# A change to a kernel

A Trainium2 kernel in raw Bass. Each change is traced through the code before it is run; then its result is given, and at the end why.

## The inputs

From the reference program:

~~~python
kernel_name = 'mk_prb_d1_jaxref_r4_78d7f6'
_drawn_inputs = setup_inputs
def setup_inputs(seed: int=0):
    np.random.seed(seed)
    _w = jnp.asarray
    def _L0_attn_setup():
        import jax, jax.numpy as jnp
        import numpy as np
        D_MODEL = 256
        D_STATE = 16
        D_CONV = 4
        EXPAND = 2
        D_INNER = D_MODEL * EXPAND
        B_SZ = 2
        SEQ = 1024
        key = jax.random.key(seed)
        ks = jax.random.split(key, 11)
        rn = lambda i, shape, scale=1.0: jax.random.normal(ks[i], shape, jnp.float32) * scale
        return {'x': rn(0, (B_SZ, SEQ, D_MODEL)), 'W_in': rn(1, (D_MODEL, D_INNER), D_MODEL ** (-0.5)), 'b_in': rn(2, (D_INNER,), 0.01), 'conv_w': rn(3, (D_INNER, 1, D_CONV), 0.1), 'conv_b': rn(4, (D_INNER,), 0.01), 'A': rn(5, (D_STATE, D_STATE), 0.1), 'Bp': rn(6, (D_STATE,)), 'Cp': rn(7, (D_STATE,)), 'Dp': rn(8, (1,)), 'W_out': rn(9, (D_INNER, D_MODEL), D_INNER ** (-0.5)), 'b_out': rn(10, (D_MODEL,), 0.01)}
    _L0_attn_in = _L0_attn_setup()
    def _L0_ffn_setup():
        import jax, jax.numpy as jnp
        import numpy as np
        NUM_HEADS = 16
        TOP_K = 2
        key = jax.random.key(seed)
        ks = jax.random.split(key, 5)
        B, S, D, E = (4, 512, 256, 8)
        scale = 0.02
        return {'x': jax.random.normal(ks[0], (B, S, D), dtype=jnp.float32), 'W_qkv': jax.random.normal(ks[1], (D, 3 * D), dtype=jnp.float32) * scale, 'b_qkv': jnp.zeros((3 * D,), dtype=jnp.float32), 'W_gate': jax.random.normal(ks[2], (D, E), dtype=jnp.float32) * scale, 'b_gate': jnp.zeros((E,), dtype=jnp.float32), 'W_experts': jax.random.normal(ks[3], (E, D, D), dtype=jnp.float32) * scale, 'b_experts': jnp.zeros((E, D), dtype=jnp.float32)}
    _L0_ffn_in = _L0_ffn_setup()
    _d = {'L0_attn_x': _L0_attn_in['x'], 'L0_attn_W_in': _L0_attn_in['W_in'], 'L0_attn_b_in': _L0_attn_in['b_in'], 'L0_attn_conv_w': _L0_attn_in['conv_w'], 'L0_attn_conv_b': _L0_attn_in['conv_b'], 'L0_attn_A': _L0_attn_in['A'], 'L0_attn_Bp': _L0_attn_in['Bp'], 'L0_attn_Cp': _L0_attn_in['Cp'], 'L0_attn_Dp': _L0_attn_in['Dp'], 'L0_attn_W_out': _L0_attn_in['W_out'], 'L0_attn_b_out': _L0_attn_in['b_out'], 'L0_ffn_W_qkv': _L0_ffn_in['W_qkv'], 'L0_ffn_b_qkv': _L0_ffn_in['b_qkv'], 'L0_ffn_W_gate': _L0_ffn_in['W_gate'], 'L0_ffn_b_gate': _L0_ffn_in['b_gate'], 'L0_ffn_W_experts': _L0_ffn_in['W_experts'], 'L0_ffn_b_experts': _L0_ffn_in['b_experts']}
    _x0 = _d['L0_attn_x']
    _d['L0_attn_x'] = jax.random.normal(jax.random.fold_in(jax.random.key(seed), 1), (8, 512, 256), dtype=_x0.dtype)
    del _x0
    return _d
def setup_inputs(seed=0):
    import zlib
    import numpy as np
    out = dict(_drawn_inputs(seed))
    spreads = {'L0_ffn_b_qkv': (0.0, 0.1),
     'L0_ffn_b_gate': (0.0, 0.273),
     'L0_ffn_b_experts': (0.0, 0.361)}
    factors = {'L0_attn_b_in': 8.0, 'L0_attn_b_out': 6.082, 'L0_ffn_W_qkv': 4.433}
    for name, (base, spread) in spreads.items():
        noise = np.random.default_rng([zlib.crc32(name.encode()), seed]).standard_normal(out[name].shape)
        drawn = base * np.exp(spread * noise) if base else spread * noise
        out[name] = jnp.asarray(drawn.astype(out[name].dtype))
    for name, factor in factors.items():
        out[name] = (out[name] * factor).astype(out[name].dtype)
    return out
~~~

## The kernel

This version passes the check below. Parts that the changes do not touch are left out, as marked.

~~~python
from collections import namedtuple
from contextlib import ExitStack
import concourse.bass as bass
from concourse import mybir
F32 = mybir.dt.float32
F32R = mybir.dt.float32r
I32 = mybir.dt.int32
ALU = mybir.AluOpType
ACT = mybir.ActivationFunctionType
AX = mybir.AxisListType
NB = 8
NG = 4 * NB
STEPS = 8 * NG
LAG = 11
END = STEPS + LAG + 7
NP = 3
NM = 2
NPAIR = NB // 2
NT = 23
NTILES = NPAIR * NT
BLOCKS = (1, 1, 1, 2)
W_QK, W_VG, W_E0, W_E1, W_IN, W_OUT, W_E2, W_E3 = range(8)
# ... lines 23 to 38 left out
def plan():
# ... lines 40 to 132 left out
    units, n, item, uses, frees, held = {}, 0, 0, [0] * 3, [0] * 3, [None] * 3
    used, free = [-9] * 3, [-9] * 3
    for t, row in steps.items():
        units[t] = []
        for k, (kind, b, i) in enumerate(row):
# ... lines 138 to 143 left out
            if kind == "E":
                free[bank] = u.read + 1
            elif kind == "Z":
                free[bank] = END if i == 0 else t
                if i == 1:
                    free[units[t][-1].bank] = t
            item += 2 * (kind == "O")
            held[bank] = u
            units[t].append(u)
# ... lines 153 to 159 stand in the diff
        ("y1", "DVE", 9, 5), ("k1", "DVE", 9, 5), ("t", "POOL", 10, 5), ("c", "POOL", 10, 5), ("h0", "POOL", 10, 5),
        ("h1", "POOL", 10, 5), ("l", "DVE", 11, 6)]
ON = {name: on for name, on, _, _ in GATE}
TILES = [(2 * (n // NT) + 1, n % NT) for n in range(NTILES)]
def tile(kind, n):
    return UNIT[kind, *TILES[n]]
def ranked(p):
    return UNIT["R", 2 * p + 1, 0].read
def gate_at(t, engine):
    for b in range(NB):
        for name, on, *late in GATE:
            if on == engine and UNIT["V", b, 3].t + 1 + late[b == NB - 1] == t:
                yield b, name
def early(t):
    return AT[t - 1][-1:] if t - 1 in AT else []
def late(t):
# ... lines 176 to 191 stand in the diff
            return ctx.enter_context(nc.sbuf_tensor(name, shape, dt))
        def sem(name):
            return ctx.enter_context(nc.semaphore(name))
        def F(ap):
            return ap.bitcast(F32)
# ... lines 197 to 199 left out
        TB = ctx.enter_context(nc.psum_tensor("TB", [128, 2, 512], F32))
        qst = sb("qst", [128, 3, 2, 512], F32R)
        kst = sb("kst", [128, 3, 2, 512], F32R)
# ... lines 203 to 217 left out
        qkh = sb("qkh", [128, 2, 512], F32R)
        qkl = sb("qkl", [128, 2, 512], F32R)
# ... lines 220 to 232 left out
        V = sb("V", [128, 2, 4, 16, 17])
        acc = sb("acc", [128, 3, 4, 256])
# ... lines 235 to 237 left out
        ys = sb("ys", [128, 2, 512])
# ... lines 239 to 262 left out
        ysb = sb("ysb", [128, 3, 256])
# ... lines 264 to 271 left out
        ex = sb("ex", [1, 2, NT])
        exi = sb("exi", [1, NT], I32)
        k128 = sb("k128", [128, 8])
        lower = sb("lower", [128, 8, 8])
        nth = sb("nth", [1, NT])
# ... lines 277 to 283 stand in the diff
        braw = tiny[32:42, 2, 0:256]
        bhi = halves[32:42, 0, :]
        blo = halves[32:42, 1, :]
        srs = th[0:5, :]
        am = ot[0:16, 128:160].rearrange("p (a c) -> p a c", a=2)
# ... lines 289 to 295 stand in the diff
        xln = xl[:, :].rearrange("p (a c) -> p a c", a=4)
        zh = xh[:, :].rearrange("p (a c) -> p a c", a=2)
        zl = xl[:, :].rearrange("p (a c) -> p a c", a=2)
        s_w = [sem(f"w_in{i}") for i in range(8)]
        s_c = [sem(f"const_in{i}") for i in range(8)]
# ... lines 301 to 316 stand in the diff
        s_free = [sem(f"bank_free{i}") for i in range(3)]
        s_hi = [sem(f"w_hi{i}") for i in range(8)]
        s_ex, s_mh, s_ot = sem("exp_done"), sem("max_hi"), sem("ot_copied")
        s_xgh = sem("x_rows_hi")
        s_xTh, s_V, s_qkh, s_zh = sem("xT_hi"), sem("V_copied"), sem("qk_hi"), sem("z_hi")
        s_th, s_yh, s_xh, s_mc = sem("tanh_done"), sem("y_hi"), sem("x_hi"), sem("mt_filled")
        s_pm0, s_Rh, s_bh = sem("decay_done"), sem("R_hi"), sem("b_hi")
        s_lo = [sem(f"w_lo{i}") for i in range(8)]
        s_init = sem("vector_init")
        s_mx = sem("max_done")
        s_bn, s_ag, s_ve, s_xn = sem("bn_done"), sem("aggr_done"), sem("var_done"), sem("xn_done")
        s_cv, s_y, s_rc = sem("conv_taps"), sem("y_done"), sem("recip_done")
        s_pos = sem("places")
        s_kv, s_kp, s_Rl = sem("krylov_copied"), sem("kernel_row"), sem("R_lo")
        s_bw, s_bl = sem("bias_products"), sem("b_lo")
        s_tri, s_num = sem("rank_consts"), sem("numbers")
        s_id, s_pc, s_pad, s_rs = sem("identity"), sem("pool_consts"), sem("pads"), sem("rstd_done")
        s_hp, s_wr = sem("half_power"), sem("ranks")
        s_xl, s_yl, s_mt, s_ad = sem("x_lo"), sem("y_lo"), sem("mt_added"), sem("att_added")
        s_gate = {"DVE": sem("gate_vector"), "POOL": sem("gate_pool"), "ACT": sem("gate_scalar")}
        def kp_rows(w):
            return w.rearrange("(k p) n -> p k n", p=128)
        stages = [
            (Pt[:, 0, :, :], wqk, wqkh[:, :, :], wqkl[:, :, :], 1.0),
            (Pt[:, 1, :, :].rearrange("p a c -> p (a c)")[:, 0:528].rearrange("p (k n) -> p k n", k=2), wvg,
             wvh[:, :, :], wvl[:, :, :], 1.0),
            (Bt[:, 0:2, :], wexp[:, 0:512], weh[:, :, 0:512], wel[:, :, 0:512], 1.0),
            (Bt[:, 2:4, :], wexp[:, 512:1024], weh[:, :, 512:1024], wel[:, :, 512:1024], 1.0),
            (Pt[:, 2, :, :], win, winh[:, :, :], winl[:, :, :], 1.0),
            (raw4[:, :, :], wout, wouth[:, :, :], woutl[:, :, :], 0.5),
            (raw2[:, :, :], wexp[:, 1024:1536], weh[:, :, 1024:1536], wel[:, :, 1024:1536], 1.0),
            (raw3[:, :, :], wexp[:, 1536:2048], weh[:, :, 1536:2048], wel[:, :, 1536:2048], 1.0),
# ... lines 349 to 355 stand in the diff
        def full(kind, b, i):
            u = UNIT[kind, b, i]
            return s_full[u.bank], u.use
        def freed(kind, b, i):
            u = UNIT[kind, b, i]
            return s_free[u.bank], u.frees
        def bank_read(u):
            return (s_mc, u.item + 2) if u.kind == "O" else (s_free[u.bank], u.frees)
# ... lines 364 to 370 stand in the diff
            return s_x[b % 3], 16 * (b // 3 if b % 3 == 0 else b // 3 + 1)
        PLACES = ("more", "tiles", "prior", "first", "rank", "mine", "place", "placei", "end", "over", "expert", "last",
                  "exi")
        def placed(p, name):
            return s_pos, len(PLACES) * p + PLACES.index(name) + 1
        def picks(b, k):
# ... lines 377 to 398 stand in the diff
            which = []
            def three(P, pairs, start=True, stop=True):
# ... lines 401 to 406 left out
            def unit(u):
# ... lines 408 to 410 left out
                if u.kind == "X":
                    e.wait_ge(s_mx, 8 * i + 8)
                    if i == 0:
                        e.wait_ge(s_init, 5)
# ... lines 415 to 434 left out
                elif u.kind == "Q":
                    half, w = divmod(i, 2)
# ... lines 437 to 480 left out
                elif u.kind == "M":
                    n = NT * (b // 2) + i
                    e.wait_ge(*freed("E", b, i))
# ... lines 484 to 494 left out
                elif u.kind == "O":
                    half, a2 = divmod(i, 2)
                    if a2 == 0:
                        e.wait_ge(s_yl, 4 * b + 2 * half + 2)
                        if half == 0:
                            e.wait_ge(*freed("C", b, 0))
                            if b == 0:
                                e.wait_ge(s_be, 48)
                                e.wait_ge(s_lo[W_OUT], 4)
                    for a in (2 * a2, 2 * a2 + 1):
                        o = P[:, 256 * (a % 2):256 * (a % 2) + 256]
                        ts = slice(128 * a, 128 * a + 128)
                        if half == 0:
                            e.matmul(o, cT[:, ts], be[:, :], start=True, stop=False)
                        ins = three(o, [((yh[:, 2 * half + k, ts], yl[:, 2 * half + k, ts]),
# ... lines 510 to 516 stand in the diff
                elif u.kind == "B":
                    if i == 0:
# ... lines 519 to 536 left out
            def score(t):
                g, a, jj = t // 8, t % 8 // 2, t % 2
                if t:
# ... lines 540 to 547 stand in the diff
                                   start=True, stop=True)
                ins.then_inc(s_S, 1)
            def turned(t):
# ... lines 551 to 553 left out
                else:
                    e.wait_ge(s_kp, 1)
# ... lines 556 to 562 left out
            def values(m):
                g, a = m // 4, m % 4
                e.wait_ge(s_ex, 2 * m + 2)
                if a == 0:
                    if g:
                        e.wait_ge(s_ot, g)
                    else:
                        e.wait_ge(s_init, 1)
# ... lines 571 to 573 left out
                for j in range(4):
                    ins = e.matmul(OB[32 * j:32 * j + 17, :], V[:, g // 4 % 2, a, 4 * (g % 4) + j, :],
                                   Pt[:, (2 * m + j % 2) % NP, j // 2, :], start=(a == 0), stop=(a == 3))
                ins.then_inc(s_PV, 1)
            def idle_turns(n):
                for _ in range(n):
# ... lines 580 to 589 stand in the diff
                if LAG <= t < STEPS + LAG:
                    turned(t - LAG)
# ... lines 592 to 594 left out
                for u in AT[t]:
                    unit(u)
# ... lines 597 to 608 stand in the diff
                stg, src, hi, lo, sc = stages[w]
                e.wait_ge(s_w[w], 16)
                e.activation(hi, stg, ACT.Copy, scale=sc).then_inc(s_hi[w], 1)
            def mt_copy(item, P):
                if item >= NM:
                    e.wait_ge(s_mt, item - NM + 1)
                return e.copy(mt[:, item % NM, :], P)
            def unit(u):
# ... lines 617 to 620 left out
                if u.kind == "X":
                    if i:
                        e.wait_ge(*max_rows(i - 1))
                    e.copy(mh[:, :], P[0:16, 0:128]).then_inc(s_mh, 1)
                elif u.kind == "T":
                    e.copy(xTh[:, i, :], P[:, :]).then_inc(s_xTh, 1)
                elif u.kind == "V":
                    if b >= 2 and i == 0:
                        e.wait_ge(s_PV, 16 * (b - 1))
                    e.copy(V[:, b % 2, i, :, 0:16], P[:, 0:256].rearrange("p (h d) -> p h d", h=16)).then_inc(s_V, 1)
                elif u.kind == "Q":
                    half, w = divmod(i, 2)
                    g = 4 * b + 2 * half
                    if w == 0:
# ... lines 635 to 641 stand in the diff
                    e.activation(qkh[:, w, :], P[:, :], ACT.Identity, bias=bq[:, m:m + 1]).then_inc(s_qkh, 1)
                elif u.kind == "Z":
                    e.wait_ge(*full("Z", b, 0))
                    for f in range(2):
                        e.copy(zh[:, f, :], FB[UNIT["Z", b, f].bank][:, :]).then_inc(s_zh, 1)
                elif u.kind == "Y":
# ... lines 648 to 650 left out
                    e.copy(uc[:, :], P[:, :]).then_inc(s_free[u.bank], 1)
                elif u.kind == "C":
                    if b:
                        e.wait_ge(*full("O", b - 1, 1))
                    e.copy(cT[:, :], P[0:72, :]).then_inc(s_free[u.bank], 1)
                elif u.kind == "E":
                    n = NT * (b // 2) + i
                    if n >= 2:
                        e.wait_ge(*full("M", *TILES[n - 2]))
                    e.copy(xgh[:, n % 2, :], P[:, 0:256]).then_inc(s_xgh, 1)
# ... lines 661 to 669 stand in the diff
                    for k in range(2):
                        mt_copy(u.item + k, P[:, 256 * k:256 * k + 256]).then_inc(s_mc, 1)
                elif u.kind == "B":
# ... lines 673 to 675 left out
                    e.copy(Bt[:, i, :], P[:, :]).then_inc(s_free[u.bank], 1)
            def tanh(b, d):
# ... lines 678 to 683 left out
                e.activation(th[:, :], ys[:, d % 2, :], ACT.Tanh, scale=0.5).then_inc(s_th, 1)
            def y_hi(b, d):
                e.wait_ge(s_y, 4 * b + d + 1)
                if b:
                    e.wait_ge(*full("O", b - 1, d // 2 * 2 + 1))
                elif d == 0:
                    e.wait_ge(*full("B", 0, 3))
                    e.wait_ge(s_lo[W_E2], 1)
                    e.wait_ge(s_lo[W_E3], 1)
                e.copy(yh[:, d, :], th[:, :]).then_inc(s_yh, 1)
            def x_hi(b, a):
# ... lines 695 to 697 left out
                e.copy(xhn[:, a, :], xn[:, a, :]).then_inc(s_xh, 1)
            def krylov(s):
                P = TB[:, s % 2, :]
                m = 1 << s
                e.wait_ge(s_kx, s + 1)
                if s < 8:
                    e.copy(Pm[:, (s + 1) % 2, :], P[0:16, 256:288]).then_inc(s_kv, 1)
                e.copy(V0[:, m:2 * m], P[0:16, 0:m]).then_inc(s_kv, 1)
            def at_start(t):
# ... lines 707 to 713 stand in the diff
                elif t == 4:
                    split(W_IN)
                elif t == 3:
                    split(W_E2)
                elif t == 5:
                    split(W_E3)
                elif t == 8:
                    e.wait_ge(s_br, 48)
                    e.copy(bhi, braw).then_inc(s_bh, 1)
# ... lines 723 to 726 left out
            e.dma_start(stages[W_QK][0], kp_rows(wqk)).then_inc(s_w[W_QK], 16)
            for i in (C_CP, C_DP):
                e.dma_start(*small[i]).then_inc(s_c[i], 16)
            e.dma_start(stages[W_VG][0], kp_rows(wvg)).then_inc(s_w[W_VG], 16)
            e.wait_ge(s_c[C_A], 16)
# ... lines 732 to 738 stand in the diff
                for u in early(t):
                    unit(u)
                T = t - LAG
                if 0 <= T < STEPS:
                    e.wait_ge(s_ST, T + 1)
                    if T >= NP:
                        e.wait_ge(s_PV, (T - NP) // 2 + 1)
                    else:
                        e.wait_ge(s_lo[(W_QK, W_VG, W_IN)[T]], 1)
                    e.activation(Pt[:, T % NP, :, :], TB[:, :, :], ACT.Exp, scale=0.25).then_inc(s_ex, 1)
                g, rest = divmod(t - LAG - 8, 8)
                if rest == 0 and 0 <= g < NG:
# ... lines 751 to 753 left out
                    else:
                        e.wait_ge(*full("G", 0, 0))
                        e.wait_ge(s_kr, 1)
# ... lines 757 to 759 left out
                    e.copy(ot[:, :], OB[:, :]).then_inc(s_ot, 1)
                for u in late(t):
                    unit(u)
                    if t == -1:
                        if (u.kind, u.i) == ("T", 1):
# ... lines 765 to 774 stand in the diff
                                         bias=dpc[:, :]).then_inc(s_kp, 1)
# ... lines 776 to 779 left out
                for b in range(NB):
# ... lines 781 to 787 left out
        def _(e):
            def split(w):
                stg, src, hi, lo, sc = stages[w]
# ... lines 791 to 795 left out
                else:
                    e.tensor_tensor(lo, stg, F(hi), ALU.subtract).then_inc(s_lo[w], 1)
# ... lines 798 to 817 left out
            def unit(u):
# ... lines 819 to 835 left out
                elif u.kind == "Q":
                    half, w = divmod(i, 2)
# ... lines 838 to 923 left out
            def gate(b, name):
# ... lines 925 to 929 left out
                src = 2 if name in ("x0", "q0") else 0
# ... lines 931 to 991 left out
            def at_start(t):
# ... lines 993 to 997 left out
                elif t == 2:
                    e.wait_ge(s_Rh, 1)
                    e.tensor_tensor(Rl[:, :], Rraw, F(Rh[:, :]), ALU.subtract).then_inc(s_Rl, 1)
                elif t == 4:
                    split(W_IN)
                elif t == 8:
                    e.wait_ge(s_bh, 1)
                    e.tensor_tensor(blo, braw, F(bhi), ALU.subtract).then_inc(s_bl, 1)
# ... lines 1006 to 1013 left out
            e.memset(OB[:, :], 0.0).then_inc(s_init, 1)
            e.memset(F(cst[:, :, :]), 0.0).then_inc(s_init, 1)
            e.memset(F(be[:, :]), 0.0).then_inc(s_init, 1)
            e.wait_ge(s_init, 2)
            e.memset(F(cst[:, :, 0:28]), 1.0).then_inc(s_init, 1)
# ... lines 1019 to 1032 stand in the diff
                    if t == tile("E", n).read + 1:
                        rows_lo(n)
                for u in early(t):
                    unit(u)
                for u in late(t):
                    unit(u)
                    if t == -1 and (u.kind, u.i) == ("T", 1):
# ... lines 1040 to 1058 left out
        def _(e):
# ... lines 1060 to 1080 left out
            def gate(b, name):
# ... lines 1082 to 1107 left out
                else:
                    if b == 0:
                        e.wait_ge(s_init, 4)
# ... lines 1111 to 1113 left out
            def split(w):
                stg, src, hi, lo, sc = stages[w]
                e.wait_ge(s_hi[w], 1)
                e.tensor_tensor(lo, stg, F(hi), ALU.subtract).then_inc(s_lo[w], 1)
            def unit(u):
                if u.kind == "O":
                    for k in range(2):
# ... lines 1121 to 1141 stand in the diff
                                         None).then_inc(s_sc, 16)
            def gather(n):
                p, j = divmod(n, NT)
                if j == 0:
                    e.wait_ge(s_sid, 16 * (p + 1))
                    e.wait_ge(s_xs, 16 * (2 * p + 2))
                if n >= 3:
# ... lines 1149 to 1170 stand in the diff
            e.affine_select(out=ident[:, :], in_=ident[:, :], compare_op=ALU.not_equal, fill=1.0, base=0,
                            pattern=[[-1, 128]], channel_multiplier=1).then_inc(s_id, 1)
            e.wait_ge(s_id, 2)
            e.memset(kp, 0.0).then_inc(s_id, 1)
            e.wait_ge(s_id, 3)
            for h in range(2):
                e.memset(F(kst[64 * h + 32:64 * h + 64, 0, :, :]), -1.0).then_inc(s_pad, 1)
# ... lines 1178 to 1182 left out
            for r in (1, 2):
                for h in range(2):
                    e.memset(F(kst[64 * h + 32:64 * h + 64, r, :, :]), -1.0).then_inc(s_pad, 1)
# ... lines 1186 to 1188 left out
            e.memset(V[:, :, :, :, 16:17], 1.0).then_inc(s_pc, 1)
# ... lines 1190 to 1193 left out
            e.wait_ge(s_tri, 3)
            e.affine_select(out=upper[:, :], in_=upper[:, :], compare_op=ALU.is_gt, fill=0.0, base=0, pattern=[[1, 128]],
# ... lines 1196 to 1215 stand in the diff
                        e.wait_ge(s_xh, 4 * b + a + 1)
                        e.tensor_tensor(xln[:, a, :], xn[:, a, :], F(xhn[:, a, :]), ALU.subtract).then_inc(s_xl, 1)
                for g in range(NG):
                    if t == UNIT["P", g // 4, g].read + 1:
# ... lines 1220 to 1231 left out
                for b, d in y_read(t - 7):
# ... lines 1233 to 1236 left out
                    e.tensor_tensor(yl[:, d, :], th[:, :], F(yh[:, d, :]), ALU.subtract).then_inc(s_yl, 1)
                for p in range(NPAIR):
# ... lines 1239 to 1241 left out
                        if t == ranked(p) + 2 + k // BLOCKS[p]:
                            scatter(p, k)
# ... lines 1244 to 1252 stand in the diff
                e.dma_start(*small[c]).then_inc(s_c[c], 16)
            def load_w(w):
                e.dma_start(stages[w][0], kp_rows(stages[w][1])).then_inc(s_w[w], 16)
            def load_x(b):
                e.dma_start(acc[:, b % 3, :, :], x[b].rearrange("(a p) d -> p a d", p=128)).then_inc(s_x[b % 3], 16)
            def stack(g):
                for h in range(2):
                    half_stack(e, g, h, s_st[g % 3])
            def max_row(g):
                e.wait_ge(*freed("X", g // 4, g))
                for h in range(2):
                    for k, m in enumerate((mh, ml)):
                        row = slice(64 * h + 48 + k, 64 * h + 49 + k)
                        e.dma_start(F(qst[row, g % 3, :, :]), F(m[8 * h:8 * h + 8, :])).then_inc(s_mr[g % 3], 16)
            for a in range(4):
                e.dma_start(acc[:, 0, a, :], x[0, 128 * a:128 * a + 128, :]).then_inc(s_x0[a], 16)
            for i in (C_BQ, C_BG, C_CW):
                load_const(i)
            load_w(W_E0)
            load_w(W_E1)
            e.dma_start(bwr[0:4, :], cwt).then_inc(s_bt, 16)
            e.dma_start(bwr[4:5, :], cb).then_inc(s_bt, 16)
# ... lines 1275 to 1288 stand in the diff
                if t == 3:
                    e.wait_ge(*freed("G", 0, 0))
                    e.wait_ge(s_kr, 1)
                    for k, shift in enumerate((0, 1, 2, 3, 3)):
                        e.dma_start(srs[k:k + 1, :], srow[:, shift:shift + 512]).then_inc(s_srs, 16)
                if t == 10:
                    e.wait_ge(s_bl, 1)
                    e.wait_ge(s_init, 3)
                    for part, src in ((slice(0, 10), bhi), (slice(10, 20), blo), (slice(20, 28), bhi[0:8, :])):
                        e.dma_start(F(be[part, :]), F(src)).then_inc(s_be, 16)
# ... lines 1299 to 1301 left out
                for b in range(NB):
                    if t == max(LN[b] + 5, 1 + b):
# ... lines 1304 to 1319 stand in the diff
                        e.wait_ge(s_sc, 256 * (p + 1))
                        e.dma_start(sid[:, p % 2, :, :],
                                    tab[128 * NT * p:128 * NT * p + 128 * NT, :].rearrange("(j p) w -> p j w", p=128)
                                    ).then_inc(s_sid, 16)
def kernel(**inputs):
# ... lines 1325 to 1333 left out
    lay = {
# ... lines 1335 to 1352 left out
        "wexp": t["L0_ffn_W_experts"].transpose(1, 0, 2).reshape(256, 2048),
        "bexp": t["L0_ffn_b_experts"],
    }
    nc = _bacc.Bacc("TRN2", target_bir_lowering=False, num_devices=1)
    arrays, args = {}, []
    for name, a in lay.items():
        a = _np.ascontiguousarray(a)
# ... lines 1360 to 1369 stand in the diff
~~~

## The check

Each version is built for the chip and then run in the instruction-level simulator with its race detector on. The run must end, and the outputs must be finite and agree with the reference within bounds. A version can fail by a data race, a semaphore race, a deadlock, NaN or inf, wrong values, a read of memory that it has not written, or a refusal by the build. The simulator fills memory that was never written with NaN and refuses most reads of bytes that still belong to an earlier tile. The race detector takes semaphore waits and drains, with what follows from them, as order. Queue order serves between TensorE's matmuls and transposes, except in the row-tile case below; on another engine it does not order a compute instruction's write after an earlier compute instruction's read, whatever the distance. It also counts as data races, when nothing orders them, two engines on one PSUM bank and 32-partition quadrant, reads included; two matmuls from different row tiles of one tiling mode into one bank and quadrant; and two Pool instructions in which different Q7 cores both read or both write the same 16 partitions, the cores being counted from each operand's start partition. A wait on an engine's compute instruction covers its earlier compute instructions. Most reads of SBUF or PSUM bytes last written under another tensor's name are refused, padding included.

## Change 1, to the kernel above

~~~diff
--- before.py
+++ after.py
@@ -153,7 +153,7 @@
     return units, xh, ln
 AT, XH, LN = plan()
 UNIT = {(u.kind, u.b, u.i): u for units in AT.values() for u in units}
-KRYLOV = {("T", 1): (6, 7), ("Q", 0): (8,)}
+KRYLOV = {("T", 1): (2, 3), ("Q", 0): (4,), ("Q", 1): (5,), ("V", 0): (6,), ("V", 1): (7,), ("V", 2): (8,)}
 GATE = [("m", "DVE", 0, 0), ("s", "POOL", 1, 0), ("e", "ACT", 2, 1), ("z", "DVE", 3, 2), ("r", "DVE", 3, 2),
         ("g", "POOL", 4, 2), ("x0", "DVE", 5, 3), ("q0", "DVE", 5, 3), ("w0", "POOL", 6, 3), ("y0", "DVE", 7, 4),
         ("k0", "DVE", 7, 4), ("d", "DVE", 7, 4), ("x1", "DVE", 7, 4), ("q1", "DVE", 7, 4), ("w1", "POOL", 8, 4),
@@ -176,16 +176,14 @@
     return AT[t][:-1] if t in AT else []
 def store_at(b):
     return max(UNIT["P", b, 4 * b + 3].read + 2, UNIT["O", b, 3].read + 3)
-def sums_at(t):
-    return [("S", b) for b in range(NB) if store_at(b) == t] + [("M", n) for n in range(NTILES)
-                                                                if tile("M", n).read + 2 == t]
-SUMS = {what: k + 1 for k, what in enumerate(w for t in range(END + 2) for w in sums_at(t))}
+def add_at(b, c):
+    return max([tile("M", NT * (b // 2) + NT - 1).read + 3] + [store_at(n) + 1 for n in (b, b ^ 1)]) + c
 def gate_count(b, name):
     mine = [n for n, on, _, _ in GATE if on == ON[name]]
     return b * len(mine) + mine.index(name) + 1
 def y_read(t):
     return [(u.b, u.i) for u in early(t) + late(t) if u.kind == "Y"]
-def program(nc, x, wqk, bqk, wvg, bv, bg, win, bin_, cw, cwt, cb, A, AT_, Bp, Cp, Dp, wout, bout, wexp, bexp, out, kd, rd, xs, tab):
+def program(nc, x, wqk, bqk, wvg, bv, bg, win, bin_, cw, cwt, cb, A, AT_, Bp, Cp, Dp, wout, bout, wexp, bexp, out, xs, tab, yb):
     ctx = ExitStack()
     with ctx:
         def sb(name, shape, dt=F32):
@@ -277,7 +275,7 @@
         sid = sb("sid", [128, 2, NT, 4], I32)
         idg = sb("idg", [128, 8, 2, 4], I32)
         cpc = sb("cpc", [16, 1])
-        dpc = sb("dpc", [1, 1])
+        dpc = sb("dpc", [128, 1])
         srow = tiny[0:1, 0:2, :].rearrange("p a c -> p (a c)")
         bwr = tiny[0:5, 2, :]
         binr = tiny[0:4, 3, :]
@@ -289,7 +287,7 @@
         Pm = ot[0:16, 192:256].rearrange("p (a c) -> p a c", a=2)
         V0 = th[0:16, :]
         W1 = ot[:, 0:192]
-        kp = ys[0:1, :, :].rearrange("p a c -> p (a c)")[:, 0:768]
+        kp = ysb[:, :, :].rearrange("p n c -> p (n c)")
         Rraw = ys[:, :, :].rearrange("p a c -> p (a c)")[:, 0:640]
         onesf = ot[:, 0:1]
         xhn = xh[:, :].rearrange("p (a c) -> p a c", a=4)
@@ -301,16 +299,17 @@
         s_x0 = [sem(f"x0_in{i}") for i in range(4)]
         s_x = [sem(f"x_in{i}") for i in range(3)]
         s_st = [sem(f"stack_in{i}") for i in range(3)]
-        s_st0 = sem("first_stack_in")
+        s_st0 = [sem(f"first_stack_in{i}") for i in range(2)]
         s_mr = [sem(f"max_rows_in{i}") for i in range(3)]
-        s_kd, s_rd, s_rr = sem("kd_out"), sem("rd_out"), sem("rraw_in")
+        s_rr = [sem(f"rraw_in{i}") for i in range(2)]
         s_bt, s_srs = sem("bias_rows_in"), sem("step_rows_in")
         s_br, s_be = sem("bias_raw_in"), sem("be_in")
-        s_xs, s_zero, s_tin = sem("x_rows_out"), sem("out_zeroed"), sem("places_out")
+        s_xs, s_tin, s_out = sem("x_rows_out"), sem("places_out"), sem("stored")
         s_sid = sem("places_in")
         s_sc = sem("places_scattered")
         s_xg = [sem(f"x_rows_in{i}") for i in range(3)]
-        s_sum = sem("summed")
+        s_ys = [sem(f"y_rows_out{i}") for i in range(3)]
+        s_sum = [sem(f"summed{b}") for b in range(NB)]
         s_S, s_ST, s_PV = sem("S_done"), sem("ST_done"), sem("PV_done")
         s_full = [sem(f"bank_full{i}") for i in range(3)]
         s_kx, s_kr = sem("krylov_mm"), sem("response_mm")
@@ -349,7 +348,7 @@
         ]
         small = [
             (am[:, 0, :], A), (am[:, 1, :], AT_), (V0[:, 0:1], Bp.rearrange("(p o) -> p o", o=1)),
-            (cpc[:, :], Cp.rearrange("(p o) -> p o", o=1)), (dpc[:, :], Dp.rearrange("(p o) -> p o", o=1)),
+            (cpc[:, :], Cp.rearrange("(p o) -> p o", o=1)), (dpc[:, :], bass.AP(Dp.tensor, 0, [[0, 128], [1, 1]])),
             (bq[:, :], bqk), (bgb[:, :], bg), (cwc[:, :, :], cw),
         ]
         C_A, C_AT, C_BP, C_CP, C_DP, C_BQ, C_BG, C_CW = range(8)
@@ -364,7 +363,7 @@
         def gate_done(b, name):
             return s_gate[ON[name]], gate_count(b, name)
         def stacked(g):
-            return s_st[g % 3], 192 * (g // 3 + 1) - 96 * (g % 3 == 0)
+            return s_st[g % 3], 192 * (g // 3 + 1) - 96 * (g % 3 < 2)
         def max_rows(g):
             return s_mr[g % 3], 64 * (g // 3 + 1)
         def x_loaded(b):
@@ -377,22 +376,27 @@
             return pick[:, 4 * (b % 2):4 * (b % 2) + 4, k, :]
         def gates(b, k):
             return idg[:, 4 * (b % 2):4 * (b % 2) + 4, k, 2].bitcast(F32)
-        def summed(what):
-            return s_sum, 16 * SUMS[what]
+        def sent(n):
+            return s_ys[n % 3], 16 * (n // 3 + 1)
         def half_stack(e, g, h, s):
             r, p = g % 3, 64 * (g % 2) + 32 * h
             b, half = g // 4, g % 4 // 2
-            for i in (0, 1):
-                e.wait_ge(*freed("Q", b, 2 * half + i))
             if g >= 3:
                 e.wait_ge(s_ST, 8 * (g - 2))
             else:
                 e.wait_ge(s_pad, 2 * g + 2)
             src = slice(p, p + 32)
-            for k, (q_part, k_part) in enumerate(((qkh, qkh), (qkh, qkl), (qkl, qkh))):
-                dst = slice(64 * h + 16 * k, 64 * h + 16 * k + 16)
-                e.dma_start(F(qst[dst, r, :, :]), F(q_part[src, 0, :])).then_inc(s, 16)
-                e.dma_start(F(kst[dst, r, :, :]), F(k_part[src, 1, :])).then_inc(s, 16)
+            for w, stack, low in ((0, qst, 2), (1, kst, 1)):
+                e.wait_ge(s_qkh, 4 * b + 2 * half + w + 1)
+                for k in [n for n in range(3) if n != low] + [low]:
+                    if k == low:
+                        e.wait_ge(*freed("Q", b, 2 * half + w))
+                    dst = slice(64 * h + 16 * k, 64 * h + 16 * k + 16)
+                    e.dma_start(F(stack[dst, r, :, :]), F((qkl if k == low else qkh)[src, w, :])).then_inc(s, 16)
+        def shifted_rows(e, k, s):
+            src = kp[16 * k:16 * k + 1, :]
+            e.dma_start(Rraw[16 * k:16 * k + 16, :],
+                        bass.AP(src.tensor, src.offset + 128 - 16 * k, [[src.ap[0][0], 1], [-1, 16], [1, 640]])).then_inc(s, 16)
         block = ctx.enter_context(nc.Block())
         @block.tensor
         def _(e):
@@ -510,7 +514,8 @@
                                          (wouth[:, 2 * half + k, :], woutl[:, 2 * half + k, :])) for k in range(2)],
                                     start=(half == 1))
                 elif u.kind == "G":
-                    e.wait_ge(s_rr, 16)
+                    e.wait_ge(s_rr[0], 64)
+                    e.wait_ge(s_rr[1], 64)
                     e.wait_ge(s_pc, 2)
                     for c, (lo, n, r) in enumerate(((0, 512, 128), (128, 384, 128), (256, 256, 128), (384, 128, 128))):
                         ins = e.matmul(P[0:1, lo:lo + n], onesf, Rraw[:, r:r + n], start=(c == 0), stop=(c == 3))
@@ -540,8 +545,8 @@
                     e.wait_ge(s_mx, t)
                 if t % 8 == 0:
                     e.wait_ge(*stacked(g))
-                if t == 0:
-                    e.wait_ge(s_st0, 96)
+                if t in (0, 8):
+                    e.wait_ge(s_st0[t // 8], 96)
                 for h in range(2):
                     rows = slice(64 * h, 64 * h + 48)
                     ins = e.matmul(SB[:, h, :], qst[rows, g % 3, jj, 128 * a:128 * a + 128], kst[rows, g % 3, jj, :],
@@ -580,10 +585,10 @@
                     e.matmul(OB[:, 0:128], ident[:, :], ident[:, :], start=True, stop=True)
             e.wait_ge(s_id, 2)
             e.wait_ge(s_init, 1)
-            idle_turns(5)
-            for s in range(6):
+            idle_turns(10)
+            for s in range(2):
                 krylov(s)
-                idle_turns(1)
+                idle_turns(2)
             for t in range(-1, END):
                 if 0 <= t < STEPS:
                     score(t)
@@ -597,12 +602,13 @@
                     if t == -1:
                         for s in KRYLOV.get((u.kind, u.i), ()):
                             krylov(s)
-                        if (u.kind, u.i) == ("Q", 1):
+                            idle_turns(2 * (u.kind == "T"))
+                        if (u.kind, u.i) == ("V", 3):
                             e.wait_ge(s_kv, 17)
                             e.wait_ge(s_c[C_CP], 16)
-                            e.matmul(TB[0:1, 1, :], cpc[:, :], V0[:, :], start=True, stop=True).then_inc(s_kr, 1)
-                if t == -1:
-                    idle_turns(10)
+                            e.matmul(TB[:, 1, :], cpc[:, 0:1].to_broadcast([16, 128]), V0[:, :], start=True,
+                                     stop=True).then_inc(s_kr, 1)
+                            idle_turns(4)
         @block.scalar
         def _(e):
             def split(w):
@@ -635,7 +641,8 @@
                         if g:
                             e.wait_ge(*stacked(g - 1))
                             if g == 2:
-                                e.wait_ge(s_st0, 96)
+                                e.wait_ge(s_st0[0], 96)
+                                e.wait_ge(s_st0[1], 96)
                         else:
                             e.wait_ge(s_c[C_BQ], 16)
                     m = 2 * w + half
@@ -661,9 +668,10 @@
                 elif u.kind == "M":
                     n = NT * (b // 2) + i
                     if n >= 3:
-                        e.wait_ge(*summed(("M", n - 3)))
+                        e.wait_ge(*sent(n - 3))
                     else:
-                        e.wait_ge(s_zero, 16 * NB)
+                        for k in range(2):
+                            e.wait_ge(s_rr[k], 64)
                     e.activation(ysb[:, n % 3, :], P[:, 0:256], ACT.Copy,
                                  scale=sid[:, b // 2 % 2, i, 2:3].bitcast(F32)).then_inc(s_free[u.bank], 1)
                 elif u.kind == "O":
@@ -707,7 +715,8 @@
                 if t == 0:
                     split(W_E0)
                 elif t == 2:
-                    e.wait_ge(s_rr, 16)
+                    e.wait_ge(s_rr[0], 64)
+                    e.wait_ge(s_rr[1], 64)
                     e.copy(Rh[:, :], Rraw).then_inc(s_Rh, 1)
                 elif t == 1:
                     split(W_E1)
@@ -732,7 +741,7 @@
             e.wait_ge(s_c[C_AT], 16)
             for k in range(2):
                 e.activation(Pm[:, 0, 16 * k:16 * k + 16], am[:, k, :], ACT.Tanh).then_inc(s_pm0, 1)
-            for s in range(6):
+            for s in range(2):
                 krylov(s)
             split(W_QK)
             for t in range(-1, END + 1):
@@ -765,10 +774,10 @@
                             split(W_VG)
                         for s in KRYLOV.get((u.kind, u.i), ()):
                             krylov(s)
-                        if (u.kind, u.i) == ("Q", 1):
+                        if (u.kind, u.i) == ("V", 2):
                             e.wait_ge(s_kr, 1)
                             e.wait_ge(s_id, 3)
-                            e.copy(kp[:, 256:768], TB[0:1, 1, :]).then_inc(s_kp, 1)
+                            e.copy(kp[:, 256:768], TB[:, 1, :]).then_inc(s_kp, 1)
                             e.wait_ge(s_kp, 1)
                             e.wait_ge(s_c[C_DP], 16)
                             e.activation(kp[:, 256:257], kp[:, 256:257], ACT.Identity,
@@ -1019,14 +1028,13 @@
             e.memset(mx[:, :, :, :], 0.0).then_inc(s_init, 1)
             e.memset(srow[:, 0:3], 0.0).then_inc(s_init, 1)
             e.memset(both[:, 8, :], 0.0).then_inc(s_init, 1)
-            e.memset(ysb[:, 0, :], 0.0).then_inc(s_init, 1)
             for k in range(9):
                 layer_norm(0, k)
             split(W_QK)
             for t in range(-1, END + 1):
                 if 0 <= t < STEPS:
                     largest(t)
-                for s in range(4):
+                for s in (3, 2, 1, 0):
                     for b, d in y_read(t - s - 1):
                         conv(b, d, s)
                 for n in range(NTILES):
@@ -1121,21 +1129,16 @@
                         grow(u.item + k, u.b, 2 * (u.i % 2) + k)
             def numbers(p):
                 tin = sid[:, p % 2, :, :]
-                if p:
-                    e.wait_ge(s_sc, 256 * p)
                 if p >= 2:
-                    e.wait_ge(*summed(("M", NT * (p - 1) - 1)))
+                    for n in range(NT * (p - 1) - 3, NT * (p - 1)):
+                        e.wait_ge(*sent(n))
                 e.iota(tin[:, :, 0:1], pattern=[[0, NT], [0, 1]], base=0, channel_multiplier=1).then_inc(s_num, 1)
-                e.iota(tin[:, :, 1:2], pattern=[[0, NT], [0, 1]], base=1024 * ((p - 1) % NPAIR),
-                       channel_multiplier=1).then_inc(s_num, 1)
+                e.iota(tin[:, :, 1:2], pattern=[[128, NT], [0, 1]], base=2048, channel_multiplier=1).then_inc(s_num, 1)
                 e.memset(tin[:, :, 2:4].bitcast(F32), 0.0).then_inc(s_num, 1)
-                for k in range(2):
-                    e.iota(idg[:, :, :, k:k + 1], pattern=[[128, 8], [0, 2], [0, 1]], base=1024 * p * k,
-                           channel_multiplier=1).then_inc(s_num, 1)
             def scatter(p, k):
                 e.wait_ge(*placed(p, "placei"))
                 e.wait_ge(s_tin, 16 * (p + 1))
-                e.wait_ge(s_num, 1 + 5 * p + 5)
+                e.wait_ge(s_num, 3 + 3 * p + 3)
                 for c in range(2):
                     n = 2 * k + c
                     e.indirect_dma_start(tab, bass.IndirectOffsetOnAxis(placei[:, n:n + 1], 0), idg[:, k, c, :],
@@ -1149,22 +1152,20 @@
                     e.wait_ge(*full("E", *TILES[n - 3]))
                 e.indirect_dma_start(xg[:, n % 3, :], None, xs[p],
                                      bass.IndirectOffsetOnAxis(sid[:, p % 2, j, 0:1], 0)).then_inc(s_xg[n % 3], 16)
-            def add(what):
-                kind, k = what
-                if SUMS[what] > 1:
-                    e.wait_ge(s_sum, 16 * SUMS[what] - 16)
+            def send(n):
+                e.wait_ge(*freed("M", *TILES[n]))
+                e.indirect_dma_start(yb[n // NT], bass.IndirectOffsetOnAxis(sid[:, n // NT % 2, n % NT, 1:2], 0),
+                                     ysb[:, n % 3, :], None).then_inc(s_ys[n % 3], 16)
+            def add(b, c):
+                p = b // 2
+                if c == 0:
+                    e.wait_ge(s_out, 16 * b + 16)
+                    for n in range(NT * p + NT - 3, NT * p + NT):
+                        e.wait_ge(*sent(n))
                 else:
-                    e.wait_ge(s_zero, 16 * NB)
-                if kind == "S":
-                    e.wait_ge(s_ad, 4 * k + 4)
-                    e.wait_ge(s_mt, UNIT["O", k, 3].item + 2)
-                    e.dma_start(out[k].rearrange("(a p) d -> p a d", p=128), acc[:, k % 3, :, :],
-                                accum_op=ALU.add).then_inc(s_sum, 16)
-                else:
-                    e.wait_ge(*freed("M", *TILES[k]))
-                    e.indirect_dma_start(out.rearrange("b t d -> (b t) d"),
-                                         bass.IndirectOffsetOnAxis(sid[:, k // NT % 2, k % NT, 1:2], 0),
-                                         ysb[:, k % 3, :], None, compute_op=ALU.add).then_inc(s_sum, 16)
+                    e.wait_ge(s_sum[b], 16)
+                e.dma_start(out[b], yb[p][1024 * c + 512 * (b % 2):1024 * c + 512 * (b % 2) + 512, :],
+                            accum_op=ALU.add, max_dma_last_dim=8192).then_inc(s_sum[b], 16)
             e.memset(mhalf[:, :], -0.5).then_inc(s_hp, 1)
             e.memset(ident[:, :], 0.0).then_inc(s_id, 1)
             e.wait_ge(s_id, 1)
@@ -1196,20 +1197,20 @@
                             channel_multiplier=-1).then_inc(s_tri, 1)
             e.affine_select(out=lower[:, :, :], in_=lower[:, :, :], compare_op=ALU.is_gt, fill=0.0, base=0,
                             pattern=[[1, 8], [-1, 8]], channel_multiplier=0).then_inc(s_tri, 1)
-            half_stack(e, 0, 1, s_st0)
+            half_stack(e, 0, 1, s_st0[0])
+            half_stack(e, 1, 1, s_st0[1])
             for k in range(8):
                 e.memset(k128[:, k:k + 1], 128.0 * k).then_inc(s_tri, 1)
             for j in range(NT):
                 e.memset(nth[:, j:j + 1], float(j)).then_inc(s_tri, 1)
             e.memset(idg[:, :, :, 2:4].bitcast(F32), 0.0).then_inc(s_num, 1)
+            for k in range(2):
+                e.iota(idg[:, :, :, k:k + 1], pattern=[[128, 8], [1024 * k, 2], [0, 1]], base=0,
+                       channel_multiplier=1).then_inc(s_num, 1)
             e.wait_ge(s_kp, 2)
-            e.dma_start(kd[:, 0:768], kp).then_inc(s_kd, 16)
-            e.wait_ge(s_kd, 16)
-            e.dma_start(bass.AP(rd.tensor, 0, [[897, 128], [1, 767]]),
-                        bass.AP(kd.tensor, 1, [[0, 128], [1, 767]])).then_inc(s_rd, 16)
-            e.wait_ge(s_rd, 16)
-            e.dma_start(Rraw, rd[:, 127:767]).then_inc(s_rr, 16)
-            for t in range(-1, END + 2):
+            for k in range(4, 8):
+                shifted_rows(e, k, s_rr[1])
+            for t in range(-1, END + 8):
                 for b in range(NB):
                     a = t - XH[b] - 1
                     if 0 <= a < 4:
@@ -1244,9 +1245,14 @@
                 for n in range(NTILES):
                     if t == tile("E", n).t - 4:
                         gather(n)
-                for what in sums_at(t):
-                    add(what)
-            e.wait_ge(s_sum, 16 * len(SUMS))
+                    if t == tile("M", n).read + 2:
+                        send(n)
+                for c in range(2):
+                    for b in range(NB):
+                        if t == add_at(b, c):
+                            add(b, c)
+            for b in range(NB):
+                e.wait_ge(s_sum[b], 32)
         @block.sync
         def _(e):
             def load_const(c):
@@ -1275,14 +1281,16 @@
             e.dma_start(binr, bin_).then_inc(s_bt, 16)
             for part, src in ((slice(32, 40), bexp), (slice(40, 41), bout), (slice(41, 42), bv)):
                 e.dma_start(tiny[part, 2, 0:256], src).then_inc(s_br, 16)
-            for w in (W_IN, W_E2, W_OUT):
+            load_x(1)
+            for w in (W_IN, W_E2, W_OUT, W_E3):
                 load_w(w)
             half_stack(e, 0, 0, s_st[0])
-            stack(1)
-            load_x(1)
-            load_w(W_E3)
+            half_stack(e, 1, 0, s_st[1])
+            e.wait_ge(s_kp, 2)
+            for k in range(4):
+                shifted_rows(e, k, s_rr[0])
             load_x(2)
-            for t in range(0, END + 2):
+            for t in range(0, END + 8):
                 g, rest = divmod(t + 5, 8)
                 if rest == 0 and 2 <= g < NG:
                     stack(g)
@@ -1304,16 +1312,16 @@
                         e.wait_ge(s_xn, 4 * b + 4)
                         e.dma_start(xs[b // 2][512 * (b % 2):512 * (b % 2) + 512, :].rearrange("(a p) d -> p a d", p=128),
                                     xn[:, :, :]).then_inc(s_xs, 16)
-                    if t == 9 + b:
-                        e.wait_ge(s_init, 8)
-                        e.dma_start(out[b].rearrange("(a p) d -> p a d", p=128),
-                                    ysb[:, 0:1, :].to_broadcast([128, 4, 256])).then_inc(s_zero, 16)
-                    if b >= 3 and t == store_at(b - 3) + 2:
-                        e.wait_ge(*summed(("S", b - 3)))
-                        load_x(b)
+                    if t == store_at(b):
+                        e.wait_ge(s_ad, 4 * b + 4)
+                        e.wait_ge(s_mt, UNIT["O", b, 3].item + 2)
+                        e.dma_start(out[b].rearrange("(a p) d -> p a d", p=128), acc[:, b % 3, :, :]).then_inc(s_out, 16)
+                        if b + 3 < NB:
+                            e.wait_ge(s_out, 16 * b + 16)
+                            load_x(b + 3)
                 for p in range(NPAIR):
                     if t == max(ranked(p) - 8, 1):
-                        e.wait_ge(s_num, 1 + 5 * p + 5)
+                        e.wait_ge(s_num, 3 + 3 * p + 3)
                         e.dma_start(tab[128 * NT * p:128 * NT * p + 128 * NT, :].rearrange("(j p) w -> p j w", p=128),
                                     sid[:, p % 2, :, :]).then_inc(s_tin, 16)
                     if t == ranked(p) + 3 + 8 // BLOCKS[p]:
@@ -1360,10 +1368,9 @@
         arrays[f"in_{name}"] = a
         args.append(nc.dram_tensor(f"in_{name}", a.shape, _mybir.dt.from_np(a.dtype), kind="ExternalInput").ap())
     o = nc.dram_tensor("out_0", (8, 512, 256), _mybir.dt.float32, kind="ExternalOutput").ap()
-    kd = nc.dram_tensor("kd", (1, 768), _mybir.dt.float32, kind="Internal").ap()
-    rd = nc.dram_tensor("rd", (128, 896), _mybir.dt.float32, kind="Internal").ap()
+    yb = [nc.dram_tensor(f"yb{p}", (2048 + 128 * NT, 256), _mybir.dt.float32, kind="Internal").ap() for p in range(NPAIR)]
     xs = [nc.dram_tensor(f"xs{p}", (1024, 256), _mybir.dt.float32, kind="Internal").ap() for p in range(NPAIR)]
     tab = nc.dram_tensor("tab", (128 * NTILES, 4), _mybir.dt.int32, kind="Internal").ap()
-    program(nc, *args, o, kd, rd, xs, tab)
+    program(nc, *args, o, xs, tab, yb)
     r = _run(nc, [arrays], core_ids=[0])
     return r.results[0]["out_0"]
~~~

### Trace

1. Hunks in diff order.
- `KRYLOV`: steps 2..8 move onto units T1, Q0, Q1, V0, V1, V2.
- `sums_at`/`SUMS` go and `add_at` arrives; `program` loses `kd`, `rd` and gains `yb`.
- `dpc` becomes [128,1]; `kp` moves from `ys` row 0 to all of `ysb`, 768 wide.
- Semaphores: `s_st0` and `s_rr` become pairs; `s_out`, `s_ys[3]`, `s_sum[8]` are new; `s_kd`, `s_rd`, `s_zero` go.
- `Dp` load: step-0 broadcast over 128 partitions.
- `stacked`: the 96 reduction now covers residues 0 and 1.
- `sent`, the `half_stack` rewrite (`s_qkh` waits), `shifted_rows`.
- TensorE: G waits, score waits, idle turns, response matmul over 128 rows of `TB` bank 1.
- ScalarE: Q and M waits, `Rh` waits, `kp` copy on 128 partitions.
- VectorE: the `ysb` memset goes; the conv tap order changes.
- Pool: `numbers`, `send`, `add`, one-time `idg` iotas, `s_rr[1]` loads, a longer loop.
- Sync: load order, `s_rr[0]` loads, plain store of `out[b]` on `s_out`.
- `kernel`: the `yb` tensors.

2. Krylov counts. Does the response matmul start after every copy? Steps 0..7 give two `s_kv` increments each, and step 8 gives one: 17. TensorE waits `s_kv, 17`. Step 7 used `TB[:, 1, :]`, and its copies are inside the 17. ScalarE waits for `s_kr` after V2, while TensorE issues the response after V3. V3 needs a bank among three. The exact bank table is left out, but no printed wait of V3 depends on a ScalarE instruction behind `e.wait_ge(s_kr, 1)`. `turned(0)` rewrites `TB` after `s_kp, 1`, which is the copy that reads it. Closed on the printed lines.

3. `kp` contents. Pool's memset to 0.0 reaches `s_id` 3; ScalarE waits for 3, copies, waits for its own `s_kp` 1, waits `s_c[C_DP]`, then adds D. Both `shifted_rows` users wait `s_kp, 2`. The response has 128 identical rows, because `cpc` is broadcast as the stationary operand with 16 rows, so partition 16k holds the same vector as partition 0.

4. Are the `shifted_rows` indices right? Row p = 16k + i starts at 128 - 16k - i = 128 - p. Old route: `rd` flat p*896 + 127 + c equals p*897 + (127 - p + c), which holds `kd[128 - p + c]`. These are equal. Lowest index: p = 127 gives 1; highest: p = 0, c = 639 gives 767, the last of 768. The leading source dimension has count 1, and later steps stay in one partition, as the Trainium skill's DMA page requires. Four DMAs per semaphore give 64, and G and `Rh` wait for both 64s. `Rl` follows through `s_Rh`. Closed.

5. `ysb` reuse. For n < 3 the M copy waits `s_rr[k]` 64, so the shifted reads are complete. For n >= 3 it waits `sent(n - 3)`. Slot 0: sends 0, 3, 6 each complete before the next copy, so `s_ys[0]` reads 16, 32, 48 with no two sends in flight. Closed.

6. Stacks. g=0 and g=1 each put six DMAs (96) on `s_st[g]` and six on `s_st0[g]`. `stacked(1)` = 192 - 96 = 96, `stacked(2)` = 192, `stacked(4)` = 384 - 96 = 288 = 96 + 192. Score 0 and score 8 wait `s_st0[0]` and `[1]`. Pool has passed its four pads for g=1. High parts need `s_qkh` at 4b + 2half + w + 1, the Q unit's ordinal; the low part waits `freed("Q", ...)`. Closed.

7. `numbers` and `idg`. `s_num` is 1 + 2 = 3 from setup and 3 per pair; the waits at 6, 9, 12, 15 match. Destination column: 128j + partition + 1024c, range 0..2047. Padding: 2048 + 128j + partition, top 2048 + 2943 = 4991, and `yb[p]` has 2048 + 128*23 = 4992 rows. Is every row 0..2047 written? 2048 assignments over 8 experts need at most 16 + 7 = 23 tiles, which is NT, so capacity suffices. The removed `s_sc, 256*p` guarded the per-pair rewrite of `idg`, which is gone; the gate-column writer's own wait is in lines left out, so nothing is concluded there.

8. `sid` reuse. `numbers(2)` waits for sends 20, 21, 22 (residues 2, 0, 1), and each `s_ys` is cumulative, so all pair-0 sends are complete. Each send waited for its M copy, which follows its gather. Closed. Sends n, n+1, n+2 may overlap in `yb[p]`, but their row indices are distinct; the unordered `tab` scatters have the same form.

9. `add`. It waits for the last three sends of the pair, covering all three semaphores. c=1 waits `s_sum[b]` 16, and no later DMA is on that semaphore until then. The final wait is 32 each. The meaning of `max_dma_last_dim=8192` is not shown; its legality stays a small doubt.

10. `s_out`. One semaphore serves eight stores, and c=0 waits `s_out, 16 * b + 16`. Does that identify store b? Sync issues store b and then, only `if b + 3 < NB`, waits `16 * b + 16`.
- b=0: value 16 awaited before store 1. b=4: value 80 awaited before store 5.
- b=5, 6, 7: 8 < 8 is false and so on, hence no wait on sync after these stores.

11. Could another wait order store 6 before store 7? `s_out` is new, so every wait on it stands in the diff: sync's for b <= 4, and Pool's in `add(b, 0)`. Store 7 can only be held behind store 6's completion by a wait of 112 or more, which means `add(6, 0)` or `add(7, 0)`. `add_at(6, 0)` is at least `store_at(7) + 1`, through `for n in (b, b ^ 1)`. `store_at(7)` is itself at least `O(7,3).read + 3`. Store 7 waits for `s_ad` 32 and the `s_mt` count of O(7,3), which come from work placed before that step; neither needs `add(6, 0)`. So no chain joins the two stores.

12. Values at the end. After the wait that precedes store 5, the count is 80. Store 5 may be ordered through Pool's `add(5, 0)` if that precedes block 6's last growth; the tile table is left out. Even with 96 settled, store 6 and store 7 each add 16, in flight together. Pool's `add(6, 0)` waits for 112. That can be met by store 6, by store 7, or by a mixture such as 8 + 8. The Trainium skill's DMA page says completion is not FIFO per issuing engine and warns that two DMAs in flight on one semaphore can satisfy a wait for the earlier one.

13. Consequence: `add(6, 0)` may accumulate into `out[6]` before store 6 lands, but the primary fault is that the wait at 112 does not name its increment. It holds on every schedule, because the order is absent by construction; only the elapsed time between the stores (about 32 steps) hides it in values. `add(7, 0)` at 128 is the full total and closes. `add(4, 0)` at 80 closes by sync's wait before store 5.

14. Weighing. Krylov, shifted rows, slots and row capacity close. The certain fault is the shared `s_out` for stores 6 and 7 against the wait for 112, with an `out[6]` overlap as its consequence. The forecast is a semaphore race reported near the end of the run; the remaining doubt is whether the detector orders same-queue DMA increments.

Verdict before the run: it fails with a semaphore race (chance of passing: 32 in 100).

### Result

The version passed the check. It also gave the right result on a Trainium2 chip.

## Why change 1 passed

A near version failed with a data race:

~~~text
RaceCondition: Single-core race (core 0)
WRITE(yb0) without proper synchronization with prior op WRITE(yb0) that updates y_rows_out2 to 16, but this WRITE only waited on y_rows_out2 >= 0. Both are SDMA packets (numbered per (queue, engine) ring, over the whole run, in the order their producers registered them): prior is packet #41 on SWDGE queue 0 (qPoolDynamic) engine 7; current is packet #42 on SWDGE queue 0 (qPoolDynamic) engine 7: same ring (engine 7), but no packet from #41 up to (not including) #42 carries DMB or WB, and a bit on the later packet itself orders nothing before it. Remedy: DMB or WB on the earlier packet (or one b [cut]
[cut]
~~~

From that version to this one:

~~~diff
--- before.py
+++ after.py
@@ -1134,5 +1134,5 @@
                         e.wait_ge(*sent(n))
                 e.iota(tin[:, :, 0:1], pattern=[[0, NT], [0, 1]], base=0, channel_multiplier=1).then_inc(s_num, 1)
-                e.iota(tin[:, :, 1:2], pattern=[[0, NT], [0, 1]], base=2048, channel_multiplier=1).then_inc(s_num, 1)
+                e.iota(tin[:, :, 1:2], pattern=[[128, NT], [0, 1]], base=2048, channel_multiplier=1).then_inc(s_num, 1)
                 e.memset(tin[:, :, 2:4].bitcast(F32), 0.0).then_inc(s_num, 1)
             def scatter(p, k):
@@ -1369,5 +1369,5 @@
         args.append(nc.dram_tensor(f"in_{name}", a.shape, _mybir.dt.from_np(a.dtype), kind="ExternalInput").ap())
     o = nc.dram_tensor("out_0", (8, 512, 256), _mybir.dt.float32, kind="ExternalOutput").ap()
-    yb = [nc.dram_tensor(f"yb{p}", (2176, 256), _mybir.dt.float32, kind="Internal").ap() for p in range(NPAIR)]
+    yb = [nc.dram_tensor(f"yb{p}", (2048 + 128 * NT, 256), _mybir.dt.float32, kind="Internal").ap() for p in range(NPAIR)]
     xs = [nc.dram_tensor(f"xs{p}", (1024, 256), _mybir.dt.float32, kind="Internal").ap() for p in range(NPAIR)]
     tab = nc.dram_tensor("tab", (128 * NTILES, 4), _mybir.dt.int32, kind="Internal").ap()
~~~

The place closest to breaking is the padding rows of `yb`. `numbers` fills the destination column of `sid`, and `send` writes a full tile of 128 rows to those indices. It waits only for its own M copy, so sends n, n+1 and n+2, on three different semaphores, may be in flight together.

In the near version `pattern=[[0, NT], [0, 1]], base=2048` gave every tile the same padding rows, 2048 to 2175, in a `yb` of 2176 rows. Entries not overwritten through `tab` kept them, so two tiles with padding wrote the same bytes. The message names exactly that: WRITE(yb0) against a prior WRITE(yb0) on `y_rows_out2`, waited only at 0, with packets #41 and #42 on one ring.

With `[[128, NT], [0, 1]]` tile j pads into 2048 + 128j + partition, top row 4991 of 4992. Real assignments have distinct rows below 2048, so no two sends share a row and none needs an order. `add` reads only rows below 2048, after the pair's last three sends.

The deciding rule is the message's, and the DMA page agrees: being on one ring does not order two writes.

The trace in hindsight. Step 11 went wrong. It held that store 7 can only be held behind store 6 by a wait of 112 or more on `s_out`, and concluded that "no chain joins the two stores". Other semaphores were not followed. Store 7 waits `s_ad` 32, which needs block 7's attention, which needs `stacked(31)`, and sync issues `stack(31)` at t = 243. Each stack DMA has 16 destination and 32 source partitions, so all 16 engines. The DMA page says such an increment lands only after every earlier write of its engine. If store 6 precedes `stack(31)`, its data and increments have landed before store 7 is issued. `ot` for group 27 is copied at t = 235, so that is likely; the exact `store_at(6)` rests on unprinted lines.

Steps 12 and 13 fall with it: step 12 let store 7's increments, or an 8 + 8 mixture, meet the wait for 112, and step 13 said that this fault holds "on every schedule". Step 14 called it certain and forecast a semaphore race, which was false, while it still doubted how the detector orders such increments. Steps 7 and 8 did close the real risk through distinct rows.

To carry over. When indirect writes are left in flight together, check that their padding rows differ as well as their real ones. Before calling a shared DMA semaphore racy, follow the later DMA's other waits back to DMAs issued after the earlier one on the same queue and the same engines.
